# Regrouping of the output stores, input loads and prologue order in a raw-semaphore cross-attention and FFN kernel

A Trainium2 kernel in raw Bass, reviewed for correctness before it was run.

## The reference

~~~python
import numpy as np
import jax
import jax.numpy as jnp
def _softmax(x, axis=-1):
    return jax.nn.softmax(x, axis=axis)
def _gelu(x):
    return jax.nn.gelu(x, approximate=True)
def _silu(x):
    return jax.nn.silu(x)
def _sigmoid(x):
    return jax.nn.sigmoid(x)
def _layernorm(x, axis=-1, eps=1e-05):
    m = jnp.mean(x, axis=axis, keepdims=True)
    v = jnp.var(x, axis=axis, keepdims=True)
    return (x - m) / jnp.sqrt(v + eps)
def _scatter_add(tgt, idx, src, axis=0):
    return tgt.at[idx].add(src)
def _segment_sum(src, seg, n):
    return jax.ops.segment_sum(src, seg, n)
kernel_name = 'mk_xattn_ffn_d1_seqx_r4_4c352e'
def setup_inputs(seed: int=0):
    np.random.seed(seed)
    _w = jnp.asarray
    def _rec_inputs():
        import jax
        import jax.numpy as jnp
        _rk = jax.random.key(seed)
        x = 7.22e-05 + 1 * jax.random.normal(jax.random.fold_in(_rk, 1), (4, 512, 512), jnp.float32)
        _lenS = 512 - jax.random.randint(jax.random.fold_in(_rk, 7), (4,), 0, max(1, 512 // 4) + 1, jnp.int32)
        _lenS2 = 512 - jax.random.randint(jax.random.fold_in(_rk, 8), (4,), 0, max(1, 512 // 4) + 1, jnp.int32)
        _ctx_1024P = jax.random.normal(jax.random.fold_in(_rk, 11), (4, 16, 256), jnp.float32)
        _ctx_1024c = jax.random.dirichlet(jax.random.fold_in(_rk, 511), 0.3 * jnp.ones((16,), jnp.float32), (4, 512))
        _ctx_1024t = jnp.einsum('bsk,bkd->bsd', _ctx_1024c, _ctx_1024P)
        _ctx_1024t = _ctx_1024t * jax.lax.rsqrt(jnp.mean(jnp.square(_ctx_1024t)) + 1e-12) * 0.953939
        ctx_1024 = 2.81802e-05 + 1.00001 * (_ctx_1024t + 0.3 * jax.random.normal(jax.random.fold_in(_rk, 611), (4, 512, 256), jnp.float32))
        return (x, ctx_1024)
    x, ctx_1024 = _rec_inputs()
    def _L0_xattn_setup():
        import jax, jax.numpy as jnp
        import numpy as np
        key = jax.random.key(seed)
        ks = jax.random.split(key, 6)
        B, L, N, C, D = (8, 128, 512, 256, 128)
        return {'teacher_logits': jax.random.normal(ks[0], (B, L, N), dtype=jnp.float32), 'teacher_features': jax.random.normal(ks[1], (B, N, C), dtype=jnp.float32), 'Wq': jax.random.normal(ks[2], (D, C), dtype=jnp.float32) * (1.0 / np.sqrt(C)), 'bq': jnp.zeros((D,), dtype=jnp.float32), 'Wk': jax.random.normal(ks[3], (D, C), dtype=jnp.float32) * (1.0 / np.sqrt(C)), 'bk': jnp.zeros((D,), dtype=jnp.float32)}
    _L0_xattn_all = _L0_xattn_setup()
    _L0_xattn_in = {k: v for k, v in _L0_xattn_all.items() if k in ('Wq', 'bq', 'Wk', 'bk')}
    del _L0_xattn_all
    def _L0_ffn_setup():
        import jax, jax.numpy as jnp
        import numpy as np
        DIM = 512
        N_EXPERTS = 8
        TOP_K = 2
        key = jax.random.key(seed)
        ks = jax.random.split(key, 5)
        x = jax.random.normal(ks[0], (4, 1024, DIM), dtype=jnp.float32)
        W_up = jax.random.normal(ks[1], (DIM, DIM), dtype=jnp.float32) * (1.0 / np.sqrt(DIM))
        W_down = jax.random.normal(ks[2], (DIM, DIM), dtype=jnp.float32) * (1.0 / np.sqrt(DIM))
        W_gate = jax.random.normal(ks[3], (N_EXPERTS, DIM), dtype=jnp.float32) * (1.0 / np.sqrt(DIM))
        W_expert = jax.random.normal(ks[4], (DIM, DIM), dtype=jnp.float32) * (1.0 / np.sqrt(DIM))
        return {'x': x, 'W_up': W_up, 'W_down': W_down, 'W_gate': W_gate, 'W_expert': W_expert}
    _L0_ffn_all = _L0_ffn_setup()
    _L0_ffn_in = {k: v for k, v in _L0_ffn_all.items() if k in ('W_up', 'W_down', 'W_gate', 'W_expert')}
    del _L0_ffn_all
    return {'x': x, 'ctx_1024': ctx_1024, 'L0_xattn_Wq': _L0_xattn_in['Wq'], 'L0_xattn_bq': _L0_xattn_in['bq'], 'L0_xattn_Wk': _L0_xattn_in['Wk'], 'L0_xattn_bk': _L0_xattn_in['bk'], 'L0_ffn_W_up': _L0_ffn_in['W_up'], 'L0_ffn_W_down': _L0_ffn_in['W_down'], 'L0_ffn_W_gate': _L0_ffn_in['W_gate'], 'L0_ffn_W_expert': _L0_ffn_in['W_expert']}
def reference(x, ctx_1024, L0_xattn_Wq, L0_xattn_bq, L0_xattn_Wk, L0_xattn_bk, L0_ffn_W_up, L0_ffn_W_down, L0_ffn_W_gate, L0_ffn_W_expert):
    import jax
    import jax.numpy as jnp
    def _L0_xattn_ref(teacher_logits, teacher_features, Wq, bq, Wk, bk):
        import jax, jax.numpy as jnp
        import numpy as np
        query = jnp.einsum('bnc,dc->bnd', teacher_features, Wq) + bq
        key = jnp.einsum('bnc,dc->bnd', teacher_features, Wk) + bk
        energy = jnp.einsum('bnd,bmd->bnm', query, key)
        attention = jax.nn.softmax(energy, axis=-1)
        x_m = jnp.einsum('bln,bmn->blm', teacher_logits, attention)
        return x_m
    def _L0_ffn_ref(x, W_up, W_down, W_gate, W_expert):
        import jax, jax.numpy as jnp
        import numpy as np
        DIM = 512
        N_EXPERTS = 8
        TOP_K = 2
        logits = jnp.einsum('bsd,ed->bse', x, W_gate)
        routing_weights, selected_experts = jax.lax.top_k(logits, TOP_K)
        shared_out = jnp.einsum('bsd,od->bso', jax.nn.relu(jnp.einsum('bsd,od->bso', x, W_up)), W_down)
        rw = jax.nn.softmax(routing_weights, axis=-1)
        expert_out = jnp.einsum('bsd,do->bso', x, W_expert)
        moe_out = jnp.sum(rw, axis=-1, keepdims=True) * expert_out
        return shared_out + moe_out
    x = x + _L0_xattn_ref(_layernorm(x, axis=-1), ctx_1024, L0_xattn_Wq, L0_xattn_bq, L0_xattn_Wk, L0_xattn_bk)
    x = x + _L0_ffn_ref(_layernorm(x, axis=-1), L0_ffn_W_up, L0_ffn_W_down, L0_ffn_W_gate, L0_ffn_W_expert)
    return x
_drawn_inputs = setup_inputs
def setup_inputs(seed=0):
    import zlib
    import numpy as np
    out = dict(_drawn_inputs(seed))
    spreads = {'L0_xattn_bq': (0.0, 0.1), 'L0_xattn_bk': (0.0, 0.1)}
    factors = {}
    for name, (base, spread) in spreads.items():
        noise = np.random.default_rng([zlib.crc32(name.encode()), seed]).standard_normal(out[name].shape)
        drawn = base * np.exp(spread * noise) if base else spread * noise
        out[name] = jnp.asarray(drawn.astype(out[name].dtype))
    for name, factor in factors.items():
        out[name] = (out[name] * factor).astype(out[name].dtype)
    return out
~~~

## The kernel before

This version passed the check below.

~~~python
from contextlib import ExitStack
import concourse.bass as bass
from concourse import mybir
ALU = mybir.AluOpType
ACT = mybir.ActivationFunctionType
AX = mybir.AxisListType
F32 = mybir.dt.float32
PART = mybir.dt.float16
P = 128
W_SCALE = 2.0**4
EPS = 1e-5
def build(nc, x, xT, ctxT, WqkT, bqk, WupT, WdownT, Wexpert, WgateT, out):
    B, _, LT, D = x.shape
    KT = D // P
    L = LT * P
    CT = ctxT.shape[2]
    H = WqkT.shape[3]
    E = WgateT.shape[2]
    A_SCALE = float(D)
    assert D == L and H == P and E == 8
    es = ExitStack()
    def sb(name, shape, dt=F32):
        return es.enter_context(nc.sbuf_tensor(name, shape, dt))
    def bank(name):
        return es.enter_context(nc.psum_tensor(name, [P, 512], F32))
    def sem(name):
        return es.enter_context(nc.semaphore(name))
    with es:
        x_sb = sb("x_sb", [P, LT, D])
        xT_sb = sb("xT_sb", [P, KT, L])
        xT_hi = sb("xT_hi", [P, KT, L], PART)
        xT_lo = sb("xT_lo", [P, KT, L], PART)
        ctx_sb = sb("ctx_sb", [P, CT, L])
        ctx_hi = sb("ctx_hi", [P, CT, L], PART)
        ctx_lo = sb("ctx_lo", [P, CT, L], PART)
        qk_hi = sb("qk_hi", [P, 2, L], PART)
        qk_lo = sb("qk_lo", [P, 2, L], PART)
        attn = sb("attn", [P, KT, D])
        attnT_hi = sb("attnT_hi", [P, KT, D], PART)
        attnT_lo = sb("attnT_lo", [P, KT, D], PART)
        x2 = sb("x2", [P, LT, D])
        y = sb("y", [P, LT, D])
        yT_hi = sb("yT_hi", [P, KT, L], PART)
        yT_lo = sb("yT_lo", [P, KT, L], PART)
        hT_hi = sb("hT_hi", [P, KT, L], PART)
        hT_lo = sb("hT_lo", [P, KT, L], PART)
        base = sb("base", [P, LT, D])
        out_sb = sb("out_sb", [P, LT, D])
        wqk = sb("wqk", [P, CT, 2, H])
        wqk_hi = sb("wqk_hi", [P, CT, 2, H], PART)
        wqk_lo = sb("wqk_lo", [P, CT, 2, H], PART)
        bias = sb("bias", [P, 2])
        bias_scaled = sb("bias_scaled", [P, 2])
        wgate = sb("wgate", [P, KT, E])
        wgate_hl = sb("wgate_hl", [P, KT, 2, E], PART)
        wexp = sb("wexp", [P, KT, D])
        wexp_hi = sb("wexp_hi", [P, KT, D], PART)
        wexp_lo = sb("wexp_lo", [P, KT, D], PART)
        wup = sb("wup", [P, KT, D])
        wup_hi = sb("wup_hi", [P, KT, D], PART)
        wup_lo = sb("wup_lo", [P, KT, D], PART)
        wdown = sb("wdown", [P, KT, D])
        wdown_hi = sb("wdown_hi", [P, KT, D], PART)
        wdown_lo = sb("wdown_lo", [P, KT, D], PART)
        identity = sb("identity", [P, P])
        minus_half = sb("minus_half", [P, LT])
        neg_max = sb("neg_max", [P, KT])
        row_max = sb("row_max", [P, KT])
        row_sum = sb("row_sum", [P, KT])
        row_mean = sb("row_mean", [P, KT])
        row_inv = sb("row_inv", [P, KT])
        stats1 = sb("stats1", [P, LT, 6])
        mean_var1 = sb("mean_var1", [P, LT, 2])
        var1 = sb("var1", [P, LT])
        rstd1 = sb("rstd1", [P, LT])
        stats2 = sb("stats2", [P, LT, 6])
        mean_var2 = sb("mean_var2", [P, LT, 2])
        mean2 = sb("mean2", [P, LT])
        var2 = sb("var2", [P, LT])
        rstd2 = sb("rstd2", [P, LT])
        logits = sb("logits", [P, LT, E])
        top = sb("top", [P, LT, 8])
        top_one = sb("top_one", [P, LT])
        neg_top = sb("neg_top", [P, LT])
        top_exp = sb("top_exp", [P, LT, 2])
        top_sum = sb("top_sum", [P, LT])
        top_inv = sb("top_inv", [P, LT])
        top_prob = sb("top_prob", [P, LT, 2])
        route = sb("route", [P, LT])
        small = [bank("small0"), bank("small1")]
        turned = [bank("turned0"), bank("turned1")]
        big = [bank(f"big{i}") for i in range(4)]
        ctx_in, x_in, xT_in = sem("ctx_in"), sem("x_in"), sem("xT_in")
        wqk_in, wexp_in, wup_in, wdown_in = sem("wqk_in"), sem("wexp_in"), sem("wup_in"), sem("wdown_in")
        out_stored = [sem(f"out_stored{t}") for t in range(LT)]
        identity_ready = sem("identity_ready")
        wqk_hi_ready, wqk_split = sem("wqk_hi_ready"), sem("wqk_split")
        wexp_hi_ready, wexp_split = sem("wexp_hi_ready"), sem("wexp_split")
        wup_hi_ready, wup_split = sem("wup_hi_ready"), sem("wup_split")
        wdown_hi_ready, wdown_split = sem("wdown_hi_ready"), sem("wdown_split")
        ctx_hi_ready, ctx_split = sem("ctx_hi_ready"), sem("ctx_split")
        xT_hi_ready, xT_split = sem("xT_hi_ready"), sem("xT_split")
        proj_ready = sem("proj_ready")
        qk_hi_ready, qk_split = sem("qk_hi_ready"), sem("qk_split")
        energy_ready = sem("energy_ready")
        max_ready, neg_max_ready = sem("max_ready"), sem("neg_max_ready")
        exp_ready = sem("exp_ready")
        row_mean_ready, row_inv_ready = sem("row_mean_ready"), sem("row_inv_ready")
        attn_ready = sem("attn_ready")
        turned_ready, turned_hi_ready, turned_split = sem("turned_ready"), sem("turned_hi_ready"), sem("turned_split")
        stats1_ready, mean1_ready, var1_ready, rstd1_ready = (
            sem("stats1_ready"), sem("mean1_ready"), sem("var1_ready"), sem("rstd1_ready"))
        mix_ready = sem("mix_ready")
        x2_ready, stats2_ready, mean2_ready = sem("x2_ready"), sem("stats2_ready"), sem("mean2_ready")
        var2_ready, rstd2_ready, y_ready = sem("var2_ready"), sem("rstd2_ready"), sem("y_ready")
        gate_ready, logits_ready, top_ready, neg_top_ready = (
            sem("gate_ready"), sem("logits_ready"), sem("top_ready"), sem("neg_top_ready"))
        top_exp_ready, top_inv_ready, top_prob_ready, route_ready = (
            sem("top_exp_ready"), sem("top_inv_ready"), sem("top_prob_ready"), sem("route_ready"))
        expert_ready, base_ready = sem("expert_ready"), sem("base_ready")
        up_ready, hT_hi_ready, hT_split = sem("up_ready"), sem("hT_hi_ready"), sem("hT_split")
        down_ready, out_ready = sem("down_ready"), sem("out_ready")
        def energy_bank(b, m):
            return big[m] if isinstance(b, int) and b == 0 else small[m % 2]
        def expert_bank(t, last):
            return small[0] if last and t == LT - 1 else big[t]
        block = es.enter_context(nc.Block())
        def over_batches(eng, body):
            body(0, True, False)
            with eng.Fori(1, B - 1) as b:
                body(b, False, False)
            body(B - 1, False, True)
        @block.sync
        def _(sp):
            sp.dma_start(ctx_sb[:], ctxT[0]).then_inc(ctx_in, 16)
            sp.dma_start(xT_sb[:], xT[0]).then_inc(xT_in, 16)
            sp.dma_start(x_sb[:], x[0]).then_inc(x_in, 16)
            sp.dma_start(wexp[:], Wexpert).then_inc(wexp_in, 16)
            sp.dma_start(wgate[:], WgateT).then_inc(wexp_in, 16)
            sp.dma_start(wup[:], WupT).then_inc(wup_in, 16)
            sp.dma_start(wdown[:], WdownT).then_inc(wdown_in, 16)
            def body(b, first, last):
                if not last:
                    sp.wait_ge(ctx_split, b * CT + CT)
                    sp.dma_start(ctx_sb[:], ctxT[b + 1]).then_inc(ctx_in, 16)
                    sp.wait_ge(xT_split, b + 1)
                    sp.dma_start(xT_sb[:], xT[b + 1]).then_inc(xT_in, 16)
                    sp.wait_ge(x2_ready, b * LT + LT)
                    sp.dma_start(x_sb[:], x[b + 1]).then_inc(x_in, 16)
                for t in range(LT):
                    sp.wait_ge(out_ready, b * LT + t + 1)
                    sp.dma_start(out[b, :, t, :], out_sb[:, t, :]).then_inc(out_stored[t], 16)
            over_batches(sp, body)
            for t in range(LT):
                sp.wait_ge(out_stored[t], B * 16)
        @block.tensor
        def _(pe):
            def product(bank_out, lhs_hi, lhs_lo, rhs_hi, rhs_lo, n):
                for k in range(n):
                    pe.matmul(bank_out, lhs_hi(k), rhs_hi(k), start=(k == 0), stop=False)
                    pe.matmul(bank_out, lhs_hi(k), rhs_lo(k), start=False, stop=False)
                    mm = pe.matmul(bank_out, lhs_lo(k), rhs_hi(k), start=False, stop=(k == n - 1))
                return mm
            def project(b):
                pe.wait_ge(ctx_split, b * CT + CT)
                for i in range(2):
                    product(small[1 - i][:], lambda c: wqk_hi[:, c, i, :], lambda c: wqk_lo[:, c, i, :],
                            lambda c: ctx_hi[:, c, :], lambda c: ctx_lo[:, c, :], CT).then_inc(proj_ready, 1)
            def energies(b, tiles):
                for m in tiles:
                    if m == 0:
                        pe.wait_ge(qk_split, b * 2 + 2)
                    if m >= 2 and energy_bank(b, m) is small[m % 2]:
                        pe.wait_ge(exp_ready, b * KT + m - 1)
                    rows = slice(m * P, m * P + P)
                    product(energy_bank(b, m)[:], lambda k: qk_hi[:, 0, rows], lambda k: qk_lo[:, 0, rows],
                            lambda k: qk_hi[:, 1, :], lambda k: qk_lo[:, 1, :], 1).then_inc(energy_ready, 1)
            def turn(n, src):
                for k in range(KT):
                    mm = pe.transpose(turned[n % 2][:, k * P:(k + 1) * P], src[:, k * P:(k + 1) * P], identity[:])
                mm.then_inc(turned_ready, 1)
            def turn_attn(b, tiles, first=False):
                for m in tiles:
                    if m >= 2 or not first:
                        pe.wait_ge(turned_split, b * (KT + LT) + m - 1)
                    pe.wait_ge(attn_ready, b * KT + m + 1)
                    turn(m, attn[:, m, :])
            def turn_y(b, t):
                pe.wait_ge(turned_split, b * (KT + LT) + KT + t - 1)
                pe.wait_ge(y_ready, b * LT + t + 1)
                turn(KT + t, y[:, t, :])
            def mix(b, t, first):
                if t == 0:
                    pe.wait_ge(turned_split, b * (KT + LT) + KT)
                    pe.wait_ge(xT_split, b + 1)
                if not first:
                    pe.wait_ge(out_ready, b * LT + t + 1 - LT)
                rows = slice(t * P, t * P + P)
                product(big[t][:], lambda k: xT_hi[:, k, rows], lambda k: xT_lo[:, k, rows],
                        lambda k: attnT_hi[:, k, :], lambda k: attnT_lo[:, k, :], KT).then_inc(mix_ready, 1)
            def expert(b, t, first, last):
                if first and t == 0:
                    pe.wait_ge(wexp_split, 2)
                pe.wait_ge(turned_split, b * (KT + LT) + KT + t + 1)
                if t >= 2:
                    pe.wait_ge(logits_ready, b * LT + t - 1)
                rows = slice(t * P, t * P + P)
                g = small[t % 2][:, 0:2 * E]
                for k in range(KT):
                    pe.matmul(g, yT_hi[:, k, rows], wgate_hl[:, k, :, :].rearrange("p a e -> p (a e)"),
                              start=(k == 0), stop=False)
                    mm = pe.matmul(g[:, 0:E], yT_lo[:, k, rows], wgate_hl[:, k, 0, :],
                                   start=False, stop=(k == KT - 1))
                mm.then_inc(gate_ready, 1)
                if expert_bank(t, last) is big[t]:
                    pe.wait_ge(x2_ready, b * LT + t + 1)
                else:
                    pe.wait_ge(logits_ready, b * LT + t)
                product(expert_bank(t, last)[:], lambda k: yT_hi[:, k, rows], lambda k: yT_lo[:, k, rows],
                        lambda k: wexp_hi[:, k, :], lambda k: wexp_lo[:, k, :], KT).then_inc(expert_ready, 1)
            def up(b, f, first, last):
                if first and f == 0:
                    pe.wait_ge(wup_split, 1)
                if expert_bank(f, last) is big[f]:
                    pe.wait_ge(base_ready, b * LT + f + 1)
                else:
                    pe.wait_ge(x2_ready, b * LT + f + 1)
                rows = slice(f * P, f * P + P)
                product(big[f][:], lambda k: wup_hi[:, k, rows], lambda k: wup_lo[:, k, rows],
                        lambda k: yT_hi[:, k, :], lambda k: yT_lo[:, k, :], KT).then_inc(up_ready, 1)
            def down(b, t, first):
                if first and t == 0:
                    pe.wait_ge(wdown_split, 1)
                if t == 0:
                    pe.wait_ge(hT_split, b * KT + KT)
                rows = slice(t * P, t * P + P)
                product(big[t][:], lambda k: hT_hi[:, k, rows], lambda k: hT_lo[:, k, rows],
                        lambda k: wdown_hi[:, k, :], lambda k: wdown_lo[:, k, :], KT).then_inc(down_ready, 1)
            pe.wait_ge(wqk_split, 1)
            project(0)
            energies(0, range(KT))
            pe.wait_ge(identity_ready, 2)
            turn_attn(0, range(KT), first=True)
            def body(b, first, last):
                mix(b, 0, first)
                mix(b, 1, first)
                mix(b, 2, first)
                turn_y(b, 0)
                mix(b, 3, first)
                turn_y(b, 1)
                expert(b, 0, first, last)
                turn_y(b, 2)
                expert(b, 1, first, last)
                turn_y(b, 3)
                expert(b, 2, first, last)
                if not last:
                    expert(b, 3, first, last)
                    pe.wait_ge(logits_ready, b * LT + LT)
                    project(b + 1)
                else:
                    pe.wait_ge(turned_split, b * (KT + LT) + KT + LT)
                up(b, 0, first, last)
                up(b, 1, first, last)
                up(b, 2, first, last)
                if not last:
                    energies(b + 1, (0, 1))
                up(b, 3, first, last)
                if not last:
                    energies(b + 1, (2, 3))
                else:
                    expert(b, 3, first, last)
                down(b, 0, first)
                down(b, 1, first)
                if not last:
                    turn_attn(b + 1, (0, 1))
                down(b, 2, first)
                if not last:
                    turn_attn(b + 1, (2, 3))
                down(b, 3, first)
            over_batches(pe, body)
        @block.scalar
        def _(act):
            def qk_high(b):
                for i in range(2):
                    act.wait_ge(proj_ready, b * 2 + i + 1)
                    nc.scalar.activation(qk_hi[:, i, :], small[1 - i][:], ACT.Identity,
                                         bias=bias_scaled[:, i:i + 1]).then_inc(qk_hi_ready, 1)
            def exps(b, tiles):
                for m in tiles:
                    act.wait_ge(neg_max_ready, b * KT + m + 1)
                    nc.scalar.activation(attn[:, m, :], energy_bank(b, m)[:], ACT.Exp, bias=neg_max[:, m:m + 1],
                                         scale=1 / W_SCALE**2, accum_out=row_sum[:, m:m + 1]).then_inc(exp_ready, 1)
            def turned_high(b, n, to, t):
                act.wait_ge(turned_ready, b * (KT + LT) + n + 1)
                nc.scalar.copy(to[:, :, t * P:(t + 1) * P],
                               turned[n % 2][:].rearrange("p (k c) -> p k c", k=KT)).then_inc(turned_hi_ready, 1)
            def gate_exp(b, t):
                act.wait_ge(neg_top_ready, b * LT + t + 1)
                nc.scalar.activation(top_exp[:, t, :], top[:, t, 0:2], ACT.Exp, bias=neg_top[:, t:t + 1],
                                     scale=1 / W_SCALE, accum_out=top_sum[:, t:t + 1]).then_inc(top_exp_ready, 1)
            def relu_high(b, f):
                act.wait_ge(up_ready, b * KT + f + 1)
                nc.scalar.activation(hT_hi[:, f, :], big[f][:], ACT.Relu).then_inc(hT_hi_ready, 1)
            def weight_high(arrived, n, hi, w, ready, done):
                act.wait_ge(arrived, n)
                nc.scalar.mul(w, w, W_SCALE).then_inc(ready, 1)
                act.wait_ge(ready, done + 1)
                nc.scalar.copy(hi, w).then_inc(ready, 1)
            act.dma_start(wqk[:], WqkT).then_inc(wqk_in, 16)
            act.dma_start(bias[:], bqk).then_inc(wqk_in, 16)
            act.wait_ge(wqk_in, 32)
            nc.scalar.mul(wqk_hi[:], wqk[:], W_SCALE).then_inc(wqk_hi_ready, 1)
            nc.scalar.mul(bias_scaled[:], bias[:], W_SCALE).then_inc(wqk_hi_ready, 1)
            act.wait_ge(wqk_hi_ready, 2)
            qk_high(0)
            exps(0, range(KT))
            weight_high(wexp_in, 32, wgate_hl[:, :, 0, :], wgate[:], wexp_hi_ready, 0)
            weight_high(wexp_in, 32, wexp_hi[:], wexp[:], wexp_hi_ready, 2)
            for m in range(KT):
                turned_high(0, m, attnT_hi, m)
            def body(b, first, last):
                if first:
                    weight_high(wup_in, 16, wup_hi[:], wup[:], wup_hi_ready, 0)
                turned_high(b, KT + 0, yT_hi, 0)
                turned_high(b, KT + 1, yT_hi, 1)
                turned_high(b, KT + 2, yT_hi, 2)
                gate_exp(b, 0)
                turned_high(b, KT + 3, yT_hi, 3)
                if first:
                    weight_high(wdown_in, 16, wdown_hi[:], wdown[:], wdown_hi_ready, 0)
                gate_exp(b, 1)
                gate_exp(b, 2)
                if not last:
                    gate_exp(b, 3)
                if not last:
                    qk_high(b + 1)
                relu_high(b, 0)
                relu_high(b, 1)
                relu_high(b, 2)
                if not last:
                    exps(b + 1, (0, 1))
                relu_high(b, 3)
                if last:
                    gate_exp(b, 3)
                if not last:
                    exps(b + 1, (2, 3))
                    for m in range(KT):
                        turned_high(b + 1, m, attnT_hi, m)
            over_batches(act, body)
        @block.vector
        def _(dve):
            def ctx_high(b):
                dve.wait_ge(ctx_in, b * 16 + 16)
                if not isinstance(b, int) or b > 0:
                    dve.wait_ge(proj_ready, b * 2)
                nc.vector.tensor_copy(ctx_hi[:], ctx_sb[:]).then_inc(ctx_hi_ready, 1)
            def xT_high(b):
                dve.wait_ge(xT_in, b * 16 + 16)
                nc.vector.tensor_copy(xT_hi[:], xT_sb[:]).then_inc(xT_hi_ready, 1)
            def qk_low(b):
                for i in range(2):
                    dve.wait_ge(qk_hi_ready, b * 2 + i + 1)
                    nc.vector.scalar_tensor_tensor(out=qk_lo[:, i, :], in0=small[1 - i][:], scalar=bias_scaled[:, i:i + 1],
                                                   in1=qk_hi[:, i, :], op0=ALU.add, op1=ALU.subtract).then_inc(qk_split, 1)
            def maxima(b, tiles):
                for m in tiles:
                    dve.wait_ge(energy_ready, b * KT + m + 1)
                    nc.vector.tensor_reduce(row_max[:, m:m + 1], energy_bank(b, m)[:], AX.X, ALU.max).then_inc(max_ready, 1)
                    dve.wait_ge(max_ready, b * KT + m + 1)
                    nc.vector.tensor_scalar(neg_max[:, m:m + 1], row_max[:, m:m + 1], -1 / W_SCALE**2, None,
                                            ALU.mult).then_inc(neg_max_ready, 1)
            def normalize(b, tiles):
                for m in tiles:
                    dve.wait_ge(exp_ready, b * KT + m + 1)
                    nc.vector.tensor_scalar(row_mean[:, m:m + 1], row_sum[:, m:m + 1], 1.0 / D, None,
                                            ALU.mult).then_inc(row_mean_ready, 1)
                    dve.wait_ge(row_mean_ready, b * KT + m + 1)
                    nc.vector.reciprocal(row_inv[:, m:m + 1], row_mean[:, m:m + 1]).then_inc(row_inv_ready, 1)
                    dve.wait_ge(row_inv_ready, b * KT + m + 1)
                    nc.vector.tensor_scalar(attn[:, m, :], attn[:, m, :], row_mean[:, m:m + 1], row_inv[:, m:m + 1],
                                            ALU.subtract, ALU.mult).then_inc(attn_ready, 1)
            def turned_low(b, n, hi, lo, t):
                dve.wait_ge(turned_hi_ready, b * (KT + LT) + n + 1)
                cols = slice(t * P, (t + 1) * P)
                nc.vector.tensor_tensor(lo[:, :, cols], turned[n % 2][:].rearrange("p (k c) -> p k c", k=KT),
                                        hi[:, :, cols], ALU.subtract).then_inc(turned_split, 1)
            def variance1(b):
                dve.wait_ge(x_in, b * 16 + 16)
                nc.vector.bn_stats(stats1[:, 0, :], x_sb[:, 0, :]).then_inc(stats1_ready, 1)
                for t in range(1, LT):
                    dve.wait_ge(stats1_ready, b * LT + t)
                    nc.vector.bn_stats(stats1[:, t, :], x_sb[:, t, :]).then_inc(stats1_ready, 1)
                    nc.vector.bn_aggr(mean_var1[:, t - 1, :], stats1[:, t - 1, :]).then_inc(mean1_ready, 1)
                dve.wait_ge(stats1_ready, b * LT + LT)
                dve.wait_ge(mean1_ready, b * LT + LT - 1)
                nc.vector.tensor_scalar(var1[:, 0:LT - 1], mean_var1[:, 0:LT - 1, 1], EPS, A_SCALE**2,
                                        ALU.add, ALU.mult).then_inc(var1_ready, 1)
                nc.vector.bn_aggr(mean_var1[:, LT - 1, :], stats1[:, LT - 1, :]).then_inc(mean1_ready, 1)
                dve.wait_ge(mean1_ready, b * LT + LT)
                nc.vector.tensor_scalar(var1[:, LT - 1:LT], mean_var1[:, LT - 1, 1:2], EPS, A_SCALE**2,
                                        ALU.add, ALU.mult).then_inc(var1_ready, 1)
            def residual(b, t):
                dve.wait_ge(mix_ready, b * LT + t + 1)
                if t == 0:
                    dve.wait_ge(rstd1_ready, b + 1)
                nc.vector.scalar_tensor_tensor(out=x2[:, t, :], in0=big[t][:], scalar=rstd1[:, t:t + 1], in1=x_sb[:, t, :],
                                               op0=ALU.mult, op1=ALU.add).then_inc(x2_ready, 1)
                dve.wait_ge(x2_ready, b * LT + t + 1)
                nc.vector.bn_stats(stats2[:, t, :], x2[:, t, :]).then_inc(stats2_ready, 1)
                dve.wait_ge(stats2_ready, b * LT + t + 1)
                nc.vector.tensor_scalar(mean2[:, t:t + 1], stats2[:, t, 1:2], stats2[:, t, 4:5], 0.5,
                                        ALU.add, ALU.mult).then_inc(mean2_ready, 1)
                nc.vector.bn_aggr(mean_var2[:, t, :], stats2[:, t, :]).then_inc(mean2_ready, 1)
                dve.wait_ge(mean2_ready, (b * LT + t + 1) * 2)
                nc.vector.tensor_scalar(var2[:, t:t + 1], mean_var2[:, t, 1:2], EPS, None, ALU.add).then_inc(var2_ready, 1)
            def norm_y(b, t):
                dve.wait_ge(rstd2_ready, b * LT + t + 1)
                nc.vector.tensor_scalar(y[:, t, :], x2[:, t, :], mean2[:, t:t + 1], rstd2[:, t:t + 1],
                                        ALU.subtract, ALU.mult).then_inc(y_ready, 1)
            def gate(b, t):
                dve.wait_ge(gate_ready, b * LT + t + 1)
                nc.vector.tensor_reduce(logits[:, t, :], small[t % 2][:, 0:2 * E].rearrange("p (a e) -> p e a", a=2),
                                        AX.X, ALU.add).then_inc(logits_ready, 1)
                dve.wait_ge(logits_ready, b * LT + t + 1)
                nc.vector.tensor_reduce(top_one[:, t:t + 1], logits[:, t, :], AX.X, ALU.max).then_inc(top_ready, 1)
                nc.vector.max(top[:, t, :], logits[:, t, :]).then_inc(top_ready, 1)
                dve.wait_ge(top_ready, (b * LT + t + 1) * 2)
                nc.vector.tensor_scalar(neg_top[:, t:t + 1], top_one[:, t:t + 1], -1 / W_SCALE, None,
                                        ALU.mult).then_inc(neg_top_ready, 1)
            def routed(b, t, last):
                dve.wait_ge(top_exp_ready, b * LT + t + 1)
                nc.vector.reciprocal(top_inv[:, t:t + 1], top_sum[:, t:t + 1]).then_inc(top_inv_ready, 1)
                dve.wait_ge(top_inv_ready, b * LT + t + 1)
                nc.vector.tensor_scalar(top_prob[:, t, :], top_exp[:, t, :], top_inv[:, t:t + 1], 1 / W_SCALE,
                                        ALU.mult, ALU.mult).then_inc(top_prob_ready, 1)
                dve.wait_ge(top_prob_ready, b * LT + t + 1)
                nc.vector.tensor_reduce(route[:, t:t + 1], top_prob[:, t, :], AX.X, ALU.add).then_inc(route_ready, 1)
                dve.wait_ge(route_ready, b * LT + t + 1)
                dve.wait_ge(expert_ready, b * LT + t + 1)
                nc.vector.scalar_tensor_tensor(out=base[:, t, :], in0=expert_bank(t, last)[:], scalar=route[:, t:t + 1], in1=x2[:, t, :],
                                               op0=ALU.mult, op1=ALU.add).then_inc(base_ready, 1)
            def relu_low(b, f):
                dve.wait_ge(hT_hi_ready, b * KT + f + 1)
                nc.vector.scalar_tensor_tensor(out=hT_lo[:, f, :], in0=big[f][:], scalar=0.0, in1=hT_hi[:, f, :],
                                               op0=ALU.max, op1=ALU.subtract).then_inc(hT_split, 1)
            def finish(b, t):
                dve.wait_ge(down_ready, b * LT + t + 1)
                dve.wait_ge(base_ready, b * LT + t + 1)
                if not isinstance(b, int) or b > 0:
                    dve.wait_ge(out_stored[t], b * 16)
                nc.vector.scalar_tensor_tensor(out=out_sb[:, t, :], in0=big[t][:], scalar=1 / W_SCALE**2, in1=base[:, t, :],
                                               op0=ALU.mult, op1=ALU.add).then_inc(out_ready, 1)
            ctx_high(0)
            dve.wait_ge(ctx_hi_ready, 1)
            nc.vector.tensor_tensor(ctx_lo[:, 0, :], ctx_sb[:, 0, :], ctx_hi[:, 0, :], ALU.subtract).then_inc(ctx_split, 1)
            dve.wait_ge(wqk_hi_ready, 2)
            nc.vector.scalar_tensor_tensor(out=wqk_lo[:], in0=wqk[:], scalar=W_SCALE, in1=wqk_hi[:],
                                           op0=ALU.mult, op1=ALU.subtract).then_inc(wqk_split, 1)
            xT_high(0)
            qk_low(0)
            maxima(0, range(KT))
            normalize(0, range(KT))
            for m in range(KT):
                turned_low(0, m, attnT_hi, attnT_lo, m)
            variance1(0)
            def body(b, first, last):
                if not last:
                    ctx_high(b + 1)
                residual(b, 0)
                residual(b, 1)
                norm_y(b, 0)
                residual(b, 2)
                norm_y(b, 1)
                turned_low(b, KT + 0, yT_hi, yT_lo, 0)
                residual(b, 3)
                norm_y(b, 2)
                turned_low(b, KT + 1, yT_hi, yT_lo, 1)
                norm_y(b, 3)
                gate(b, 0)
                turned_low(b, KT + 2, yT_hi, yT_lo, 2)
                gate(b, 1)
                routed(b, 0, last)
                turned_low(b, KT + 3, yT_hi, yT_lo, 3)
                gate(b, 2)
                routed(b, 1, last)
                routed(b, 2, last)
                if not last:
                    gate(b, 3)
                    routed(b, 3, last)
                    qk_low(b + 1)
                relu_low(b, 0)
                if not last:
                    variance1(b + 1)
                relu_low(b, 1)
                if not last:
                    xT_high(b + 1)
                relu_low(b, 2)
                if not last:
                    maxima(b + 1, (0, 1))
                relu_low(b, 3)
                if not last:
                    maxima(b + 1, (2,))
                    normalize(b + 1, (0,))
                    maxima(b + 1, (3,))
                    normalize(b + 1, (1, 2, 3))
                else:
                    gate(b, 3)
                    routed(b, 3, last)
                finish(b, 0)
                finish(b, 1)
                if not last:
                    turned_low(b + 1, 0, attnT_hi, attnT_lo, 0)
                    turned_low(b + 1, 1, attnT_hi, attnT_lo, 1)
                finish(b, 2)
                if not last:
                    turned_low(b + 1, 2, attnT_hi, attnT_lo, 2)
                    turned_low(b + 1, 3, attnT_hi, attnT_lo, 3)
                finish(b, 3)
            over_batches(dve, body)
        @block.gpsimd
        def _(pool):
            nc.gpsimd.memset(identity[:], 0.0).then_inc(identity_ready, 1)
            pool.wait_ge(identity_ready, 1)
            nc.gpsimd.affine_select(out=identity[:], in_=identity[:], compare_op=ALU.not_equal, fill=1.0, base=0,
                                    pattern=[[-1, P]], channel_multiplier=1).then_inc(identity_ready, 1)
            nc.gpsimd.memset(minus_half[:], -0.5).then_inc(identity_ready, 1)
            pool.wait_ge(identity_ready, 3)
            def ctx_low(b, tiles):
                pool.wait_ge(ctx_hi_ready, b + 1)
                for c in tiles:
                    nc.gpsimd.tensor_tensor(ctx_lo[:, c, :], ctx_sb[:, c, :], ctx_hi[:, c, :],
                                            ALU.subtract).then_inc(ctx_split, 1)
            def weight_low(hi_ready, n, lo, w, hi, ready):
                pool.wait_ge(hi_ready, n)
                nc.gpsimd.tensor_tensor(lo, w, hi, ALU.subtract).then_inc(ready, 1)
            def xT_low(b):
                pool.wait_ge(xT_hi_ready, b + 1)
                nc.gpsimd.tensor_tensor(xT_lo[:], xT_sb[:], xT_hi[:], ALU.subtract).then_inc(xT_split, 1)
            def power1(b):
                pool.wait_ge(var1_ready, b * 2 + 2)
                nc.gpsimd.tensor_tensor(rstd1[:], var1[:], minus_half[:], ALU.pow).then_inc(rstd1_ready, 1)
            def power2(b, t):
                pool.wait_ge(var2_ready, b * LT + t + 1)
                nc.gpsimd.tensor_tensor(rstd2[:, t:t + 1], var2[:, t:t + 1], minus_half[:, 0:1], ALU.pow).then_inc(rstd2_ready, 1)
            ctx_low(0, range(1, CT))
            xT_low(0)
            power1(0)
            weight_low(wexp_hi_ready, 4, wgate_hl[:, :, 1, :], wgate[:], wgate_hl[:, :, 0, :], wexp_split)
            weight_low(wexp_hi_ready, 4, wexp_lo[:], wexp[:], wexp_hi[:], wexp_split)
            def body(b, first, last):
                for t in range(LT):
                    power2(b, t)
                if first:
                    weight_low(wup_hi_ready, 2, wup_lo[:], wup[:], wup_hi[:], wup_split)
                if not last:
                    ctx_low(b + 1, range(CT))
                if first:
                    weight_low(wdown_hi_ready, 2, wdown_lo[:], wdown[:], wdown_hi[:], wdown_split)
                if not last:
                    power1(b + 1)
                    xT_low(b + 1)
            over_batches(pool, body)
def kernel(**inputs):
    import numpy as np
    import concourse.bacc as bacc
    from concourse.bass_utils import run_bass_kernel_spmd
    def tiled(a, rows, cols):
        return np.ascontiguousarray(a.reshape(rows, P, cols).transpose(1, 0, 2))
    x = np.asarray(inputs["x"])
    ctx = np.asarray(inputs["ctx_1024"])
    B, L, D = x.shape
    C = ctx.shape[2]
    wq, wk = np.asarray(inputs["L0_xattn_Wq"]), np.asarray(inputs["L0_xattn_Wk"])
    wg = np.asarray(inputs["L0_ffn_W_gate"])
    arrays = {
        "x": np.stack([tiled(x[b], L // P, D) for b in range(B)]),
        "xT": np.stack([tiled(x[b].T, D // P, L) for b in range(B)]),
        "ctxT": np.stack([tiled(ctx[b].T, C // P, L) for b in range(B)]),
        "WqkT": np.ascontiguousarray(np.stack([tiled(wq.T, C // P, wq.shape[0]), tiled(wk.T, C // P, wk.shape[0])], axis=2)),
        "bqk": np.ascontiguousarray(np.stack([np.asarray(inputs["L0_xattn_bq"]), np.asarray(inputs["L0_xattn_bk"])], axis=1)),
        "WupT": tiled(np.asarray(inputs["L0_ffn_W_up"]).T, D // P, D),
        "WdownT": tiled(np.asarray(inputs["L0_ffn_W_down"]).T, D // P, D),
        "Wexpert": tiled(np.asarray(inputs["L0_ffn_W_expert"]), D // P, D),
        "WgateT": tiled(wg.T, D // P, wg.shape[0]),
    }
    nc = bacc.Bacc("TRN2", target_bir_lowering=False, num_devices=1)
    args = [nc.dram_tensor(f"in_{name}", a.shape, mybir.dt.from_np(a.dtype), kind="ExternalInput").ap()
            for name, a in arrays.items()]
    args.append(nc.dram_tensor("out", (B, P, L // P, D), F32, kind="ExternalOutput").ap())
    build(nc, *args)
    r = run_bass_kernel_spmd(nc, [{f"in_{name}": a for name, a in arrays.items()}], core_ids=[0])
    got = np.asarray(r.results[0]["out"]).reshape(B, P, L // P, D)
    return np.ascontiguousarray(got.transpose(0, 2, 1, 3)).reshape(B, L, D)
~~~

## The change

The change shortens the start-up of the kernel and removes small stores from the steady state. The query/key weights and biases are loaded from the sync queue with a semaphore each, and the first batch's transposes are interleaved with its softmax normalization ahead of the expert-weight split. Each finished batch except the last is written back as one whole-tile DMA, issued from the scalar queue at the start of the next batch. The last batch still goes out tile by tile from the sync queue. GpSimd prepares the next context before it splits the up-projection weights.

~~~diff
--- before.py
+++ after.py
@@ -91,10 +91,11 @@
         turned = [bank("turned0"), bank("turned1")]
         big = [bank(f"big{i}") for i in range(4)]
         ctx_in, x_in, xT_in = sem("ctx_in"), sem("x_in"), sem("xT_in")
         wqk_in, wexp_in, wup_in, wdown_in = sem("wqk_in"), sem("wexp_in"), sem("wup_in"), sem("wdown_in")
-        out_stored = [sem(f"out_stored{t}") for t in range(LT)]
+        out_stored, last_stored = sem("out_stored"), sem("last_stored")
         identity_ready = sem("identity_ready")
+        bias_in, bias_ready = sem("bias_in"), sem("bias_ready")
         wqk_hi_ready, wqk_split = sem("wqk_hi_ready"), sem("wqk_split")
         wexp_hi_ready, wexp_split = sem("wexp_hi_ready"), sem("wexp_split")
         wup_hi_ready, wup_split = sem("wup_hi_ready"), sem("wup_split")
         wdown_hi_ready, wdown_split = sem("wdown_hi_ready"), sem("wdown_split")
@@ -132,8 +133,10 @@
             body(B - 1, False, True)
         @block.sync
         def _(sp):
             sp.dma_start(ctx_sb[:], ctxT[0]).then_inc(ctx_in, 16)
+            sp.dma_start(wqk[:], WqkT).then_inc(wqk_in, 16)
+            sp.dma_start(bias[:], bqk).then_inc(bias_in, 16)
             sp.dma_start(xT_sb[:], xT[0]).then_inc(xT_in, 16)
             sp.dma_start(x_sb[:], x[0]).then_inc(x_in, 16)
             sp.dma_start(wexp[:], Wexpert).then_inc(wexp_in, 16)
             sp.dma_start(wgate[:], WgateT).then_inc(wexp_in, 16)
@@ -146,14 +149,15 @@
                     sp.wait_ge(xT_split, b + 1)
                     sp.dma_start(xT_sb[:], xT[b + 1]).then_inc(xT_in, 16)
                     sp.wait_ge(x2_ready, b * LT + LT)
                     sp.dma_start(x_sb[:], x[b + 1]).then_inc(x_in, 16)
-                for t in range(LT):
-                    sp.wait_ge(out_ready, b * LT + t + 1)
-                    sp.dma_start(out[b, :, t, :], out_sb[:, t, :]).then_inc(out_stored[t], 16)
+                else:
+                    for t in range(LT):
+                        sp.wait_ge(out_ready, b * LT + t + 1)
+                        sp.dma_start(out[b, :, t, :], out_sb[:, t, :]).then_inc(last_stored, 16)
             over_batches(sp, body)
-            for t in range(LT):
-                sp.wait_ge(out_stored[t], B * 16)
+            sp.wait_ge(out_stored, (B - 1) * 16)
+            sp.wait_ge(last_stored, LT * 16)
         @block.tensor
         def _(pe):
             def product(bank_out, lhs_hi, lhs_lo, rhs_hi, rhs_lo, n):
                 for k in range(n):
@@ -305,23 +309,26 @@
                 act.wait_ge(arrived, n)
                 nc.scalar.mul(w, w, W_SCALE).then_inc(ready, 1)
                 act.wait_ge(ready, done + 1)
                 nc.scalar.copy(hi, w).then_inc(ready, 1)
-            act.dma_start(wqk[:], WqkT).then_inc(wqk_in, 16)
-            act.dma_start(bias[:], bqk).then_inc(wqk_in, 16)
-            act.wait_ge(wqk_in, 32)
+            act.wait_ge(wqk_in, 16)
             nc.scalar.mul(wqk_hi[:], wqk[:], W_SCALE).then_inc(wqk_hi_ready, 1)
-            nc.scalar.mul(bias_scaled[:], bias[:], W_SCALE).then_inc(wqk_hi_ready, 1)
-            act.wait_ge(wqk_hi_ready, 2)
+            act.wait_ge(bias_in, 16)
+            nc.scalar.mul(bias_scaled[:], bias[:], W_SCALE).then_inc(bias_ready, 1)
+            act.wait_ge(bias_ready, 1)
             qk_high(0)
             exps(0, range(KT))
+            for m in range(KT):
+                turned_high(0, m, attnT_hi, m)
             weight_high(wexp_in, 32, wgate_hl[:, :, 0, :], wgate[:], wexp_hi_ready, 0)
             weight_high(wexp_in, 32, wexp_hi[:], wexp[:], wexp_hi_ready, 2)
-            for m in range(KT):
-                turned_high(0, m, attnT_hi, m)
             def body(b, first, last):
                 if first:
                     weight_high(wup_in, 16, wup_hi[:], wup[:], wup_hi_ready, 0)
+                else:
+                    act.wait_ge(out_ready, b * LT)
+                    act.dma_start(out[b - 1].rearrange("p t n -> p (t n)"),
+                                  out_sb[:].rearrange("p t n -> p (t n)")).then_inc(out_stored, 16)
                 turned_high(b, KT + 0, yT_hi, 0)
                 turned_high(b, KT + 1, yT_hi, 1)
                 turned_high(b, KT + 2, yT_hi, 2)
                 gate_exp(b, 0)
@@ -446,23 +453,28 @@
             def finish(b, t):
                 dve.wait_ge(down_ready, b * LT + t + 1)
                 dve.wait_ge(base_ready, b * LT + t + 1)
                 if not isinstance(b, int) or b > 0:
-                    dve.wait_ge(out_stored[t], b * 16)
+                    dve.wait_ge(out_stored, b * 16)
                 nc.vector.scalar_tensor_tensor(out=out_sb[:, t, :], in0=big[t][:], scalar=1 / W_SCALE**2, in1=base[:, t, :],
                                                op0=ALU.mult, op1=ALU.add).then_inc(out_ready, 1)
             ctx_high(0)
             dve.wait_ge(ctx_hi_ready, 1)
             nc.vector.tensor_tensor(ctx_lo[:, 0, :], ctx_sb[:, 0, :], ctx_hi[:, 0, :], ALU.subtract).then_inc(ctx_split, 1)
-            dve.wait_ge(wqk_hi_ready, 2)
+            dve.wait_ge(wqk_hi_ready, 1)
             nc.vector.scalar_tensor_tensor(out=wqk_lo[:], in0=wqk[:], scalar=W_SCALE, in1=wqk_hi[:],
                                            op0=ALU.mult, op1=ALU.subtract).then_inc(wqk_split, 1)
             xT_high(0)
+            dve.wait_ge(bias_ready, 1)
             qk_low(0)
             maxima(0, range(KT))
-            normalize(0, range(KT))
-            for m in range(KT):
-                turned_low(0, m, attnT_hi, attnT_lo, m)
+            normalize(0, (0, 1))
+            turned_low(0, 0, attnT_hi, attnT_lo, 0)
+            normalize(0, (2,))
+            turned_low(0, 1, attnT_hi, attnT_lo, 1)
+            normalize(0, (3,))
+            turned_low(0, 2, attnT_hi, attnT_lo, 2)
+            turned_low(0, 3, attnT_hi, attnT_lo, 3)
             variance1(0)
             def body(b, first, last):
                 if not last:
                     ctx_high(b + 1)
@@ -549,12 +561,12 @@
             weight_low(wexp_hi_ready, 4, wexp_lo[:], wexp[:], wexp_hi[:], wexp_split)
             def body(b, first, last):
                 for t in range(LT):
                     power2(b, t)
+                if not last:
+                    ctx_low(b + 1, range(CT))
                 if first:
                     weight_low(wup_hi_ready, 2, wup_lo[:], wup[:], wup_hi[:], wup_split)
-                if not last:
-                    ctx_low(b + 1, range(CT))
                 if first:
                     weight_low(wdown_hi_ready, 2, wdown_lo[:], wdown[:], wdown_hi[:], wdown_split)
                 if not last:
                     power1(b + 1)
~~~

## The check

The check is the build for the chip, then a run in the instruction-level simulator with its race detector on. The run must end, and the outputs must be finite and agree with the reference within bounds. The ways it can end:

A. it passes
B. a data race: two accesses to the same memory (SBUF, PSUM or DRAM) that nothing orders, a PSUM bank conflict among them
C. a semaphore race: a wait that different increments can meet, or an increment or clear that is not ordered with a wait and can change what the wait sees
D. deadlock or hang: instructions wait on each other for ever, whether the build finds the cycle, the simulator stops, or the run times out
E. NaN or inf turns up in an output or on the way
F. wrong values: finite, but they differ from the reference by more than the check allows
G. a read of memory that was never written or still holds another tile's data, or an access out of bounds
H. the build refuses the kernel: no space, an operand or instruction that the hardware rules do not allow, or a check of the builder such as low-precision accumulation
I. the chip stops the program with an error

## The review, before the run

Sizes from the inputs are B = 4, LT = KT = 4 and CT = 2. `over_batches` runs trips 0, then 1 and 2 in the loop, then 3.

**out_sb and out_stored (most changed).** Vector writes `out_sb` in `finish`. Scalar reads it by DMA after `act.wait_ge(out_ready, b * LT)`, that is at 4, 8 and 12. Each value means that all four tiles of batch b−1 are complete. The DMA raises `out_stored` to 16, 32 and 48. `finish(b, t)` waits `out_stored >= b * 16`, so batch b overwrites nothing before the store of b−1 has landed. Only one such DMA is in flight, because the next one needs `finish(b, 3)`, which already waited for the previous store. No partial counts can mix.

In trip 3 sync stores each tile after `out_ready` 13 to 16. The four DMAs share `last_stored`, but the only wait is for the full sum, `LT * 16` = 64. Sync also waits for `out_stored` at 48. DRAM regions 0 to 2 and 3 are disjoint.

**Deadlock through the new scalar wait.** At the head of trip b, scalar needs `finish(b-1, 3)`. On vector that sits behind `turned_low(b, 2..3)`. Those need `turned_high(b, 2..3)`, which scalar issues at the end of its trip b−1, before the wait. Tensor's `down(b-1, 3)` follows `turn_attn(b, (2, 3))`, which needs `turned_split` of b·8+1 and b·8+2. Both come from `turned_low(b, 0)` and `turned_low(b, 1)`, which vector issues before `finish(b-1, 2)`. There is no cycle.

**Sync now runs ahead of the outputs.** The old `out_ready` waits throttled it, so each load must stand alone.
- `ctx_sb` is reloaded after `ctx_split` reaches b·2+2. GpSimd has then finished reading, and vector's copy finished before that through `ctx_hi_ready`.
- `xT_sb` is reloaded after `xT_split`, which follows `xT_hi_ready`.
- `x_sb` is reloaded after `x2_ready` reaches b·4+4, past both the statistics and the residual.
- Each load semaphore has one steady-state DMA in flight, because the release follows the consumer's wait on the previous load.

**wqk and bias.** `wqk_hi_ready` now counts one, and its only remaining wait asks for 1. Scalar waits `wqk_in` 16 and `bias_in` 16 separately. `bias_scaled` is ordered for scalar and vector by their `bias_ready` waits before `qk_high(0)` and `qk_low(0)`. No old wait for 2 or 32 on these semaphores remains.

**Prologue interleave.** Vector finishes all maxima first, so scalar's four exps can finish before its first `turned_high`. `turned_low(0, 0)` needs transpose 0, which needs `attn_ready` 1. `turned_low(0, 1)` needs `attn_ready` 2. Both normalizations precede them.

Transpose 2 rewrites `turned[0]` after `turned_split` 1 and transpose 3 rewrites `turned[1]` after 2. `turned_low` itself waited for scalar's read, so neither bank is written under a reader. `row_mean_ready` and `row_inv_ready` still count up in tile order.

**Weight splits.** `wexp_hi_ready` still reaches 4 and is awaited at 4. Moving it after the transposes delays `wexp_split`, which `expert` awaits. On GpSimd, `ctx_low(1)` depends on `ctx_high(1)`, which needs `ctx_in` 32 and `proj_ready` 2. Neither depends on `wup_split`, so the swap closes no loop. `power1(1)` needs `relu_low(0, 0)`, which needs `wup_split`, issued earlier on GpSimd.

**Shapes and build.** `out[b - 1].rearrange("p t n -> p (t n)")` merges contiguous dimensions into [128, 2048], matching `out_sb`. Index `b - 1` is 0 or 1 in the loop and 2 at the end. Dynamic indices (`x[b + 1]`) and subtraction in loop expressions already occur in the earlier version. The semaphore total is unchanged: four out, four in.

**Numerics.** No arithmetic changed.

The place deserving the least trust is the dynamic store on the scalar queue, both for its register index and for its wait. Both check out on paper.

Chances: A 92%, B 2%, C 1.5%, D 1.5%, E 0.3%, F 0.7%, G 0.5%, H 1.2%, I 0.3%.

Forecast: A

## The result

The version passed the check.

## Which parts matter

Each of these was run through the same check:

- the change without its part at lines 309 to 320 (from `act.dma_start(wqk[:], WqkT).then_inc(wqk_in, 16)`) of the kernel before: failed with a data race ("RaceCondition: Single-core race (core 0) / WRITE(wqk) without proper synchronization with prior op WRITE(wqk) that updates wqk_in to 16, but this WRITE only waited on wqk_in >= 0. Both are SDMA packets (numbered per (queue, engine) ring, over the whole run, in the order their producers registered them): prior is packets on HWDGE queue of Activation (qActDynamicHW) engines 0,1,2,3,4,5,6,7,8,9,10,11,12,13,14,15 (#0 on engine 0); current is packets on HWDGE queue of SP (qSPDynamicHW) engines 0,1,2,3,4,5,6,7,8,9,10,11,12,13,14,15 (#1 on engine 0): different ")

## Why

**Loads of wqk and bias.** Two parts of the change have to agree here: sync gains `sp.dma_start(wqk[:], WqkT).then_inc(wqk_in, 16)`, and scalar loses its own copy. The run with the scalar part left out shows why. Both queues then wrote `wqk`, and the tool reported a data race in which "this WRITE only waited on wqk_in >= 0". In the full change each tensor has one writer.

The counts follow the move. `wqk_hi_ready` now rises once, and vector waits `dve.wait_ge(wqk_hi_ready, 1)`. Had the old wait for 2 stayed, nothing would have met it and vector would have stopped before `wqk_split` (not run). `bias_scaled` has its own `bias_ready`, which scalar awaits before `qk_high(0)`. Vector's wait on it looks redundant, since `qk_low` already waits for `qk_hi_ready`; no run removed it.

**The whole-tile store.** Scalar waits `act.wait_ge(out_ready, b * LT)`, so at 4, 8 and 12 all four `finish` writes of the previous batch are complete. The store raises `out_stored` to 16, 32 and 48. `dve.wait_ge(out_stored, b * 16)` keeps each `finish` of batch b off `out_sb` until that store has landed.

The next store needs the next batch's `finish` calls, which waited for the previous one, so only one store is in flight on this semaphore. Leaving vector's wait out would let `finish` write a buffer the DMA may still read (not run).

**The last batch.** Four stores share `last_stored`, and the only wait is for `LT * 16` = 64. No partial sum is taken as proof that any one tile has landed. The Trainium skill's page "DMA: Bandwidth & Descriptors" says an intermediate value does not tell which bytes have landed, so a wait for 16 there would not have been enough to release tile 0. No tile is reused afterwards, so none is needed.

**The wait at the head of scalar's trip.** In code order, vector's `finish(b, 3)` stands after `turned_low(b + 1, 2, ...)` and `turned_low(b + 1, 3, ...)`. Those need scalar's `turned_high(b + 1, m, ...)`, which stands at the end of scalar's trip, ahead of the next trip's wait on `out_ready`. On scalar's queue those holders are therefore issued before the waiter. If the store and its wait stood before those `turned_high` calls, scalar would wait for `finish` while vector waited for scalar: a hang (not run).

**Sync without the output throttle.** In trips 0 to 2 sync no longer waits for `out_ready`. Each reload still follows its readers: `ctx_split` at `b * CT + CT`, `xT_split` at `b + 1`, `x2_ready` at `b * LT + LT`. Those increments come after the consumers have waited for the previous load, so no load semaphore has two batches in flight.

**Prologue and GpSimd order.** All of `maxima(0, range(KT))` precedes the interleave, so scalar's exps do not depend on it. `normalize(0, (0, 1))` precedes `turned_low(0, 0, ...)`, and tensor's third transpose waits for `turned_split` 1 before reusing `turned[0]`. On GpSimd, `ctx_low(1)` needs `ctx_high(1)`, which does not depend on `wup_split`.

**What stays open.** Only the scalar prologue part (its loads, its counts and the place of its `turned_high` calls together) was tested by removal. That the other orderings are needed rests on reading. Nothing shown tells whether the change is faster.

## On a chip

The pass gives no time on a chip. The Trainium skill's page "DMA: Bandwidth & Descriptors" says that DMAs issued from the sync and scalar queues run on the same 16 DMA engines, so changing the queue saves only issue time; whether the merged store or the reordered prologue gains anything would have to be measured. That the semaphore counts order the accesses on a chip rests on the code and on that page's rule that the full increment means the data has landed.

## The review in hindsight

The forecast was right. The deciding step was the trace of the new scalar wait: "Those need `turned_high(b, 2..3)`, which scalar issues at the end of its trip b−1, before the wait." It placed the holder ahead of the waiter in scalar's program. The count of one outstanding store, "because the next one needs `finish(b, 3)`", settled the shared `out_stored`.

There is a real gap. For `wqk` the review counted the waits ("`wqk_hi_ready` now counts one") but never said that scalar's own two loads had been removed. The part left out shows that this removal is what keeps two queues from writing `wqk` unordered. The removed `act.dma_start(wqk[:], WqkT)` line in the diff shows the point without a run.

## What to carry to other kernels

When a load moves to another queue, check that the old issue is gone as well as that the new one is there: two queues writing one tensor are not ordered by sharing a completion semaphore. Then recount every wait on the semaphores whose increments were split or moved. When several DMAs in flight share a semaphore, check that each wait asks for the full sum of all that can have been issued by then, except those whose issue already waited for the ones it counts. When a store moves to another engine's stream, list what that engine issues after the new wait and make sure the awaited instruction needs none of it.
